# A change to a kernel

A Trainium2 kernel in Tile for eight cores. Each change is traced through the code before it is run; then its result is given, and at the end why.

## The inputs

From the reference program:

~~~python
kernel_name = 'mk_adj_preln_d2_adj_256_b15b07'
~~~

The reference program's inputs, by name, type and shape, before any split over the cores:

~~~text
x: bfloat16 [64, 256, 256]
adj: bfloat16 [64, 256, 256]
L0_gnn_w_se: bfloat16 [3, 256]
L0_gnn_b_se: bfloat16 [3]
L0_gnn_conv1_w: bfloat16 [256, 256, 1]
L0_gnn_bn1_g: bfloat16 [256]
L0_gnn_bn1_b: bfloat16 [256]
L0_gnn_bn1_m: bfloat16 [256]
L0_gnn_bn1_v: bfloat16 [256]
L0_gnn_conv2_w: bfloat16 [256, 256, 17]
L0_gnn_bn2_g: bfloat16 [256]
L0_gnn_bn2_b: bfloat16 [256]
L0_gnn_bn2_m: bfloat16 [256]
L0_gnn_bn2_v: bfloat16 [256]
L0_gnn_w_msg: bfloat16 [256, 256]
L0_gnn_b_msg: bfloat16 [256]
L0_gnn_w_ih: bfloat16 [768, 512]
L0_gnn_b_ih: bfloat16 [768]
L0_gnn_w_hh: bfloat16 [768, 256]
L0_gnn_b_hh: bfloat16 [768]
L1_gnn_weight: bfloat16 [512, 256]
L1_gnn_bias: bfloat16 [256]
~~~

## The kernel

This version passes the check below. Lines that stand in the diff are not repeated here, as marked.

~~~python
import contextlib
from concourse import mybir, bass
from concourse.libnrt import PhysicalAddress, get_dma_mask_from_physical, logical_to_physical_core_id
AF = mybir.ActivationFunctionType
ALU = mybir.AluOpType
BF = mybir.dt.bfloat16
F32 = mybir.dt.float32
# ... lines 8 to 17 stand in the diff
        to = logical_to_physical_core_id(arm.logical - rank, arm.node_id_4)
        pa = PhysicalAddress.from_phys(to, node_id=arm.node_id_4)
        cc.remote_dma(dst[:, rank], src, remote_sem=sem, pid=pa.pnc, routing_id=pa.rid,
                      dma_engine_mask=get_dma_mask_from_physical(arm.pa.phys, to))
        if rank == 0:
            peers = [logical_to_physical_core_id(arm.logical + r, arm.node_id_4) for r in range(8)]
            total = sum(bin(get_dma_mask_from_physical(p, to)).count("1") for p in peers)
            cc.wait_inc(sem, total, acquire=[dst])
class Stream:
    def __init__(self, gen, t0, t1, work, after=(), lag=0.0):
        self.gen, self.t0, self.t1, self.work = gen, t0, t1, work
        self.after, self.lag = after, lag
        self.spent = self.ready = 0.0
        self.end = None
    def due(self):
        return self.t0 + (self.t1 - self.t0) * self.spent / self.work
    def start(self):
        if any(a.end is None for a in self.after):
            return None
        return max([self.ready] + [a.end + self.lag for a in self.after])
def schedule(streams):
    now = 0.0
    live = list(streams)
    while live:
        starts = [(st.start(), st) for st in live]
        starts = [(t, st) for t, st in starts if t is not None]
        now = max(now, min(t for t, _ in starts))
        st = min((x for t, x in starts if t <= now), key=lambda x: x.due())
        try:
            cost, delay = next(st.gen)
            now += cost
            st.spent += cost
            st.ready = now + delay
        except StopIteration:
            st.end = max(st.ready, 0.0)
            live.remove(st)
def chain(*gs):
    for g in gs:
        yield from g
def drain(g):
    for _ in g:
        pass
def kernel(tc, ins, outs):
    nc = tc.nc
# ... lines 62 to 69 stand in the diff
        cst = stack.enter_context(tc.sbuf_pool(name="cst", bufs=1))
        wk = stack.enter_context(tc.sbuf_pool(name="wk", bufs=2))
        ps = stack.enter_context(tc.psum_pool(name="ps", bufs=1))
        ov = stack.enter_context(tc.sbuf_pool(name="ov", bufs=1))
        def mmt(name="mm"):
            return ps.tile([128, 512], F32, name=name, tag="mm", bufs=6)
        def tpt(name="tp"):
            return ps.tile([128, 1024], BF, name=name, tag="tp", bufs=2)
        idn = cst.tile([128, 128], BF, name="idn")
        mhalf = cst.tile([128, 4], F32, name="mhalf")
# ... lines 80 to 86 stand in the diff
            vrow[nm] = 2 * len(vrow) if nm != "b_hh" else 22
        row = 28
        def vload(eng, nm):
            src = ins["L0_gnn_" + nm]
            n = src.shape[0] // 128
            eng.dma_start(out=vec[:, vrow[nm]:vrow[nm] + n], in_=src[:].rearrange("(r p) -> p r", p=128))
        w1 = cst.tile([128, 2, 256], BF, name="w1")
        wse = cst.tile([128, 256], BF, name="wse")
        bse = cst.tile([128, 3], BF, name="bse")
        wm = cst.tile([128, 2, 256], BF, name="wm")
# ... lines 97 to 107 stand in the diff
        vload(nc.scalar, "bn2_v")
        vload(nc.sync, "bn1_v")
        vload(nc.scalar, "bn2_g")
        xload(nc.sync, 4, 8)
        nc.scalar.dma_start(out=w1[:], in_=ins["L0_gnn_conv1_w"][:, :, :].rearrange("(t p) i k -> p t (i k)", p=128))
        vload(nc.sync, "bn1_g")
        nc.sync.dma_start(out=w2[:], in_=ins["L0_gnn_conv2_w"][:, :, :])
        vload(nc.scalar, "bn1_m")
        vload(nc.scalar, "bn1_b")
        xload(nc.sync, 8, 16)
        for p in range(0, NP, 2):
            nc.sync.dma_start(out=adj_sb[:, p:p + 2].rearrange("p a t d -> p (a t) d"), in_=ar[:, 4 * p:4 * p + 8, :])
        nc.gpsimd.memset(idn[:], 0.0)
        nc.gpsimd.affine_select(out=idn[:], in_=idn[:], compare_op=ALU.not_equal, fill=1.0, base=0,
                                pattern=[[-1, 128]], channel_multiplier=1)
        nc.gpsimd.memset(mhalf[:], -0.5)
        nc.gpsimd.memset(wse[:], 0.0)
        nc.gpsimd.memset(brow[:], 0.0)
        nc.scalar.dma_start(out=wse[0:3, :], in_=ins["L0_gnn_w_se"][:, :])
        for nm in ("bn2_m", "bn2_b", "b_ih", "b_hh"):
            vload(nc.gpsimd, nm)
        nc.scalar.dma_start(out=bse[:], in_=ins["L0_gnn_b_se"][:].unsqueeze(0).to_broadcast([128, 3]))
# ... lines 130 to 148 stand in the diff
        P1 = tc.manual_schedule(engines={PE, mybir.EngineType.SP, mybir.EngineType.DVE, mybir.EngineType.Pool, mybir.EngineType.Activation})
        P1.__enter__()
        bnv = cst.tile([128, 4], F32, name="bnv")
        sc = cst.tile([128, 4], F32, name="sc")
        bi = cst.tile([128, 4], F32, name="bi")
        sco = cst.tile([128, 1], F32, name="sco")
        vT = cst.tile([128, 32], F32, name="vT")
        brz = cst.tile([128, 4], F32, name="brz")
# ... lines 157 to 163 stand in the diff
            nc.gpsimd.tensor_tensor(bnv[:], bnv[:], mhalf[:], op=ALU.pow)
            yield
            nc.vector.tensor_tensor(sc[:], bnv[:], vec[:, 4:8], op=mult)
            nc.vector.tensor_copy(sco[:], sc[:, bass.ds(ot + 2, 1)])
            yield
            nc.vector.tensor_tensor(bi[:], sc[:], vec[:, 8:12], op=mult)
            nc.vector.tensor_tensor(bi[:], vec[:, 12:16], bi[:], op=sub)
# ... lines 171 to 215 stand in the diff
            else:
                nc.vector.tensor_copy(o, i)
        def wtrans(dst, src, nk, no, engs):
            for k0 in range(nk):
                tp = tpt()
                for o in range(no):
                    nc.tensor.transpose(tp[:, o * 128:(o + 1) * 128], src[:, o, k0 * 128:(k0 + 1) * 128], idn[:])
                copy(engs[k0 % len(engs)], dst[:, k0, :], tp[:, 0:no * 128])
                yield 0.066 * no, 0.2
        w1T = cst.tile([128, 2, 256], BF, name="w1T")
        wmT = cst.tile([128, 2, 256], BF, name="wmT")
        wsT = cst.tile([128, 2, 4], BF, name="wsT")
        wihT = cst.tile([128, 4, 768], BF, name="wihT")
        whhT = cst.tile([128, 2, 768], BF, name="whhT")
        def ln_stats(src, t0, nt):
            st = wk.tile([128, 4, 6], F32, name="st")
            mv = wk.tile([128, 4, 2], F32, name="mv")
            rs = wk.tile([128, 4], F32, name="rs")
            for t in range(nt):
                nc.vector.bn_stats(st[:, t, :], src[:, t0 + t, :])
            for t in range(nt):
                nc.vector.bn_aggr(mv[:, t, :], st[:, t, :])
            nc.vector.tensor_scalar(rs[:, 0:nt], mv[:, 0:nt, 1], EPS, None, op0=add)
            nc.gpsimd.tensor_tensor(rs[:, 0:nt], rs[:, 0:nt], mhalf[:, 0:nt], op=ALU.pow)
            return mv, rs
        def ln_apply(src, dst, t0, nt, mv, rs, pool_tiles=(), act_tiles=()):
            if pool_tiles or act_tiles:
                nm = wk.tile([128, 4], F32, name="nm")
                nc.vector.scalar_tensor_tensor(nm[:, 0:nt], mv[:, 0:nt, 0], -1.0, rs[:, 0:nt], op0=mult, op1=mult)
            for t in range(nt):
                if t in pool_tiles:
                    nc.gpsimd.tensor_scalar(dst[:, t, :], src[:, t0 + t, :], rs[:, t:t + 1], nm[:, t:t + 1],
                                            op0=mult, op1=add)
                elif t in act_tiles:
                    nc.scalar.activation(dst[:, t, :], src[:, t0 + t, :], AF.Identity, scale=rs[:, t:t + 1], bias=nm[:, t:t + 1])
                else:
                    nc.vector.tensor_scalar(dst[:, t, :], src[:, t0 + t, :], mv[:, t, 0:1], rs[:, t:t + 1], op0=sub, op1=mult)
        hT = cst.tile([128, 2, NS * 256], BF, name="hT")
# ... lines 254 to 260 stand in the diff
            for i in range(2):
                for t in range(4):
                    nc.tensor.transpose(tp[:, i * 512 + t * 128:i * 512 + (t + 1) * 128], xn[:, t, i * 128:(i + 1) * 128], idn[:])
            nc.scalar.activation(hT[:, :, p * 512:(p + 1) * 512], tp[:].rearrange("p (i n) -> p i n", i=2), AF.Relu)
            yield 0.5, 1.3
            for o in range(2):
                acc = mmt()
                for k in range(2):
# ... lines 269 to 294 stand in the diff
            sp = mmt("sp")
            for j in range(8):
                c = (h * 8 + j) * 128
                for k in range(2):
                    nc.tensor.matmul(sp[:, j * 4:j * 4 + 4], hT[:, k, c:c + 128], wsT[:, k, :],
                                     start=(j == 0 and k == 0), stop=(j == 7 and k == 1), skip_group_check=True)
            s32 = wk.tile([128, 8, 3], F32, name="s32")
            nc.vector.tensor_tensor(s32[:], sp[:, 0:32].rearrange("p (j c) -> p j c", c=4)[:, :, 0:3],
                                    bse[:].unsqueeze(1).to_broadcast([128, 8, 3]), op=add)
            hl = wk.tile([128, 8, 8], BF, name="hl")
            sq = wk.tile([128, 8, 3], F32, name="sq")
            nsq = wk.tile([128, 8], F32, name="nsq")
            nc.vector.tensor_copy(hl[:, :, 0:3], s32[:])
            nc.vector.tensor_tensor(hl[:, :, 3:6], s32[:], hl[:, :, 0:3], op=sub)
            nc.vector.tensor_tensor(sq[:], s32[:], s32[:], op=mult)
            nc.vector.tensor_reduce(nsq[:], sq[:], axis=mybir.AxisListType.X, op=add, negate=True)
            nc.vector.tensor_copy(hl[:, :, 6], nsq[:])
            nc.vector.tensor_tensor(hl[:, :, 7], nsq[:], hl[:, :, 6], op=sub)
            hv = hl[:].rearrange("p (s t) c -> p s t c", t=2)
            for t in range(2):
                R = SR[:, h, t, :, :]
                nc.gpsimd.tensor_copy(R[:, :, 0:6], hv[:, :, t, 0:6])
                nc.gpsimd.tensor_copy(R[:, :, 6:9], hv[:, :, t, 0:3])
                nc.gpsimd.tensor_copy(R[:, :, 9:11], hv[:, :, t, 6:8])
                nc.gpsimd.memset(R[:, :, 11:13], 1.0)
            for s in range(4):
                Lt = SL[:, h, s, :, 32 * s:32 * s + 13]
                nc.gpsimd.tensor_scalar(Lt[:, :, 0:3], hv[:, s, :, 0:3], 2.0, None, op0=mult)
                nc.gpsimd.tensor_scalar(Lt[:, :, 3:9], hv[:, s, :, 0:6], 2.0, None, op0=mult)
                nc.gpsimd.memset(Lt[:, :, 9:11], 1.0)
                nc.gpsimd.tensor_copy(Lt[:, :, 11:13], hv[:, s, :, 6:8])
            yield 0.45, 5.0
            tp = tpt()
            for t in range(2):
                nc.tensor.transpose(tp[:, t * 128:(t + 1) * 128], SR[:, h, t, :, :].rearrange("p s c -> p (s c)"), idn[:])
            nc.vector.tensor_copy(SRT[:, h, :], tp[:, 0:256])
            tp = tpt()
            for s in range(4):
                for t in range(2):
                    c = (s * 2 + t) * 128
                    nc.tensor.transpose(tp[:, c:c + 128], SL[:, h, s, t, :], idn[:])
            nc.vector.tensor_copy(SLT[:, 4 * h:4 * h + 4, :, :].rearrange("p s t m -> p (s t m)"), tp[:])
            yield 0.66, 1.2
        def adjt(p):
            tp = tpt()
            for s in range(2):
                for m in range(2):
                    for n in range(2):
                        c = s * 512 + m * 256 + n * 128
                        nc.tensor.transpose(tp[:, c:c + 128], adj_sb[:, p, s * 2 + n, m * 128:(m + 1) * 128], idn[:])
# ... lines 345 to 350 stand in the diff
                b = 2 * p + s
                dp = mmt("dp")
                for m in range(2):
                    nc.tensor.matmul(dp[:, m * 256:(m + 1) * 256], SLT[:, b, m, :], SRT[:, b // 4, :],
                                     start=(m == 0), stop=(m == 1), skip_group_check=True)
                nc.scalar.activation(AT[:, s, :, :].rearrange("p m n -> p (m n)"), dp[:], AF.Exp)
                nc.vector.tensor_tensor(AT[:, s], AT[:, s], adjT[:, b], op=mult)
                mg = mmt("mg")
                for m in range(2):
                    o = mg[:, m * 256:(m + 1) * 256]
                    for k in range(2):
                        c = b * 256 + m * 128
                        nc.tensor.matmul(o, hT[:, k, c:c + 128], wmT[:, k, :], start=(m == 0 and k == 0), stop=(m == 1 and k == 1),
                                         skip_group_check=True)
                nc.vector.tensor_tensor(msg[:, s], mg[:].rearrange("p (m d) -> p m d", m=2),
                                        bmb[:].unsqueeze(1).to_broadcast([128, 2, 256]), op=add)
                mf = msg[:, s].rearrange("p m d -> p (m d)")
                nc.vector.tensor_scalar(mf, mf, 0.0, None, op0=ALU.max)
                yield 0.8, 0.0 if s == 0 else 2.5
            for d in range(2):
                xp = mmt("xp")
                for s in range(2):
                    for m in range(2):
                        nc.tensor.matmul(xp[:, s * 256:(s + 1) * 256], msg[:, s, m, d * 128:(d + 1) * 128], AT[:, s, m, :],
                                         start=(s == 0 and m == 0), stop=(s == 1 and m == 1), skip_group_check=True)
                copy(nc.scalar, xnT[:, d, p * 512:(p + 1) * 512], xp[:])
# ... lines 377 to 440 stand in the diff
        CC = {}
        def cc_of(g):
            if g not in CC:
                if g - 1 in CC:
                    CC[g - 1][0].__exit__(None, None, None)
                ctx = tc.collective(replica_groups=GROUPS, shared_outs=[e[:] for e in every[GRP[g][0]:GRP[g][1]]], sems=GRP[g][1] - GRP[g][0],
                                    alternate_barrier_sems=True)
                CC[g] = (ctx, ctx.__enter__())
# ... lines 449 to 454 stand in the diff
            xnp_ = [(wihT, 2 + k, xnT[:, k, N]) for k in range(2)]
            xcp = [(wihT, k, xcf[:, k, N]) for k in range(2)]
            gT = wk.tile([128, 2, 512], BF, name="gT")
            for j, b in enumerate(grp):
                GT[b] = (gT, j)
            def gate(c0, parts):
                acc = mmt()
                n = len(parts)
                for j, (wt, kt, rhs) in enumerate(parts):
                    nc.tensor.matmul(acc[:, 0:w], wt[:, kt, c0:c0 + 128], rhs, start=(j == 0), stop=(j == n - 1))
                return acc[:, 0:w]
            def tmp(name, dt=BF, tag=None):
                return wk.tile([128, 512], dt, name=name, tag=tag or name)[:, 0:w]
            for o in range(2):
                pr = gate(o * 128, hp + xnp_ + xcp)
                r = tmp("r")
                nc.scalar.activation(r, pr, AF.Sigmoid, bias=brz[:, o:o + 1])
                yield 1.58 * len(grp) / 2, 0.0
                pg = gate(512 + o * 128, hp)
                q = tmp("q")
                nc.vector.scalar_tensor_tensor(q, pg, vT[:, bhh + 4 + o:bhh + 5 + o], r, op0=add, op1=mult)
                pn = gate(512 + o * 128, xnp_ + xcp)
                npre = tmp("npre", F32, "f32")
                nc.vector.tensor_tensor(npre, pn, q, op=add)
                nn = tmp("nn")
# ... lines 480 to 488 stand in the diff
                yield 1.58 * len(grp) / 2, 0.0 if o == 0 else 3.0 if len(grp) == 2 else 2.4
        def post(b):
            gT, j = GT[b]
            g = 0 if b < GRP[0][1] else 1
            cc = cc_of(g)
            sem = cc.sems[b - GRP[g][0]]
            tp = tpt()
            for t in range(2):
                for o in range(2):
                    nc.tensor.transpose(tp[:, t * 256 + o * 128:t * 256 + (o + 1) * 128],
# ... lines 499 to 505 stand in the diff
            for i in range(2):
                for t in range(2):
                    nc.tensor.transpose(tp[:, i * 256 + t * 128:i * 256 + (t + 1) * 128], xn[:, t, i * 128:(i + 1) * 128], idn[:])
            h2 = wk.tile([128, 2, 256], BF, name="h2", bufs=2, tag="h2s")
            nc.scalar.activation(h2[:].rearrange("p i n -> p (i n)"), tp[:, 0:512], AF.Relu)
            yield 0.26, 1.0
            pp = mmt()
            for m in range(2):
                for k in range(2):
                    nc.tensor.matmul(pp[:, m * 256:(m + 1) * 256], h2[:, k, m * 128:(m + 1) * 128],
                                     wl1[:, 2 + k, :], start=(m == 0 and k == 0), stop=(m == 1 and k == 1), skip_group_check=True)
            pb = wk.tile([128, 2, 256], BF, name="pb")
            nc.scalar.activation(pb[:].rearrange("p m f -> p (m f)"), pp[:], AF.Copy)
            po = mmt()
            for n in range(2):
                o = po[:, n * 256:(n + 1) * 256]
                nc.tensor.matmul(o, e0[:], brow[:], start=(n == 0), stop=False, skip_group_check=True)
                for k in range(2):
                    nc.tensor.matmul(o, h2[:, k, n * 128:(n + 1) * 128], wl1[:, k, :], start=False, stop=False, skip_group_check=True)
            yield 1.31, 0.0
            for n in range(2):
                o = po[:, n * 256:(n + 1) * 256]
                for m in range(2):
                    nc.tensor.matmul(o, adjT[:, b, m, n * 128:(n + 1) * 128], pb[:, m, :], start=False,
                                     stop=(n == 1 and m == 1), skip_group_check=True)
            res = wk.tile([128, 512], BF, name="res", bufs=3)
            nc.vector.scalar_tensor_tensor(res[:], po[:], 0.0, x1[:].rearrange("p t d -> p (t d)"), op0=ALU.max, op1=add)
            ev = every[b]
            send_to_rank0(tc, cc, sem, ev[:], res[:])
            dst = out[:, :, :].rearrange("(r b) (t p) d -> p r (b t) d", r=8, p=128)[:, :, 2 * b:2 * b + 2]
            with tc.If(spid == 0):
                for r in range(8):
                    nc.sync.dma_start(out=dst[:, r], in_=ev[:, r].rearrange("p (j d) -> p j d", d=256))
            yield 0.53, 0.0
        def wst():
            tp = tpt()
            for k in range(2):
# ... lines 543 to 550 stand in the diff
        h2_, h3_ = head(2), head(3)
        next(h0)
        next(v)
        next(h1)
        drain(tr)
        next(v)
        next(h0)
        next(h1)
        next(h0)
        next(cw)
        drain(v)
        next(cw)
        next(h1)
        next(h0)
        next(h2_)
        next(cw)
# ... lines 567 to 587 stand in the diff
        p = [S(post(0), 50, 52, 2.4, [g0]), S(post(1), 52, 54, 2.4, [g0])]
        p += [S(post(2), 92, 98, 2.4, [g1, *p]), S(post(3), 97, 103, 2.4, [g1, *p])]
        g2 = S(gates([4, 5]), 86, 96, 9.5, [cB, g1, *p[:2]], 1.5)
        g3 = S(gates([6]), 96, 101, 4.75, [g2])
        g4 = S(gates([7]), 101, 106, 4.75, [g3])
        p += [S(post(4), 95, 98, 2.4, [g2, *p[:2]]), S(post(5), 96, 99, 2.4, [g2, *p[:2]])]
        p += [S(post(6), 97, 99, 2.4, [g3, *p[:2]])]
        p += [S(post(7), 98, 100, 2.4, [g4, *p[:2]])]
        schedule([pre, tw, xB, preB, aT, m0, m1, w, cA, cB, g0, g1, g2, g3, g4, *p])
        CC[1][0].__exit__(None, None, None)
~~~

## The check

Each version is built for the chip and then run in the instruction-level simulator with its race detector on. The run must end, and the outputs must be finite and agree with the reference within bounds. A version can fail by a data race, a semaphore race, a deadlock, NaN or inf, wrong values, a read of memory that it has not written, or a refusal by the build. The simulator fills memory that was never written with NaN and refuses most reads of bytes that still belong to an earlier tile. Tile gives a tile its slot at its first write; tiles of one tag take their slots in the order in which the code first writes them, while other ready work may be reordered; a deadlock over slots is found when the kernel is built.

## Change 1, to the kernel above

~~~diff
--- before.py
+++ after.py
@@ -8,10 +8,10 @@
 EPS = 1e-5
 ARMS = 512
 GROUPS = [list(range(8))]
-O_W2, O_ADJ, O_US, O_A, O_WH, O_B, O_UG, O_XC = 0, 0, 8704, 13824, 29056, 32768, 48000, 88960
+O_W2, O_IH, O_HH, O_US, O_X, O_D, O_E, O_UG, O_XC = 0, 0, 6144, 9216, 16384, 25088, 35968, 45760, 103104
 def input_shard_spec():
     sh = ("core_a", "core_b", "hbm")
-    return {"x": (sh, None, None), "adj": (sh, None, None), "L0_gnn_conv2_w": ("core_a", None, None)}
+    return {"x": (sh, None, None), "adj": (sh, None, None), "L0_gnn_conv2_w": ("core_a", "hbm", None)}
 def send_to_rank0(tc, cc, sem, dst, src):
     for arm in tc.SwitchCoreId([mybir.EngineType.Pool], n=ARMS):
         rank = arm.logical % 8
@@ -62,8 +62,8 @@
     x, adj, out = ins["x"], ins["adj"], outs[0]
     NS = 8
     NP = NS // 2
-    L = 68
-    M = L - 1
+    U = 34
+    L = 8 * U
     sub, add, mult = ALU.subtract, ALU.add, ALU.mult
     PE = mybir.EngineType.PE
     with contextlib.ExitStack() as stack:
@@ -80,7 +80,7 @@
         x_sb = cst.tile([128, 16, 256], BF, name="x_sb")
         xr = x[:, :, :].rearrange("b (t p) d -> p (b t) d", p=128)
         ar = adj[:, :, :].rearrange("b (t p) d -> p (b t) d", p=128)
-        w2 = ov.tile([128, 256, 17], BF, name="w2", offset=O_W2)
+        w2 = ov.tile([128, 128, 17], BF, name="w2", offset=O_W2)
         vec = cst.tile([128, 32], BF, name="vec")
         vrow = {}
         for nm in ("bn1_v", "bn2_v", "bn1_g", "bn2_g", "bn1_m", "bn2_m", "bn1_b", "bn2_b", "b_ih", "b_hh"):
@@ -97,11 +97,12 @@
         adj_sb = ov.tile([128, NP, 4, 256], BF, name="adj_sb", offset=O_XC)
         bmb = cst.tile([128, 256], BF, name="bmb")
         brow = cst.tile([128, 256], BF, name="brow")
-        wih = ov.tile([128, 6, 512], BF, name="wih", offset=O_ADJ)
-        whh = ov.tile([128, 6, 256], BF, name="whh", offset=O_WH)
+        wih = ov.tile([128, 6, 512], BF, name="wih", offset=O_IH)
+        whh = ov.tile([128, 6, 256], BF, name="whh", offset=O_HH)
         wl1 = cst.tile([128, 4, 256], BF, name="wl1")
-        SL = cst.tile([128, 2, 4, 2, 128], BF, name="SL")
-        SR = cst.tile([128, 2, 2, 4, 32], BF, name="SR")
+        SLR = cst.tile([128, 2560], BF, name="SLR", tag="xnT")
+        SL = SLR[:, 0:2048].rearrange("p (h s t m) -> p h s t m", h=2, s=4, t=2)
+        SR = SLR[:, 2048:2560].rearrange("p (h t s c) -> p h t s c", h=2, t=2, s=4)
         def xload(eng, a, b):
             eng.dma_start(out=x_sb[:, a:b, :], in_=xr[:, a:b, :])
         xload(nc.sync, 0, 4)
@@ -130,19 +131,18 @@
         nc.sync.dma_start(out=wm[:], in_=ins["L0_gnn_w_msg"][:, :].rearrange("(t p) i -> p t i", p=128))
         nc.sync.dma_start(out=bmb[:], in_=ins["L0_gnn_b_msg"][:].unsqueeze(0).to_broadcast([128, 256]))
         nc.sync.dma_start(out=brow[0:1, :], in_=ins["L1_gnn_bias"][:].unsqueeze(0))
-        nc.vector.memset(SL[:], 0.0)
-        nc.vector.memset(SR[:], 0.0)
+        nc.vector.memset(SLR[:], 0.0)
         def late_loads():
             nc.sync.dma_start(out=wih[:], in_=ins["L0_gnn_w_ih"][:, :].rearrange("(t p) i -> p t i", p=128))
             nc.sync.dma_start(out=whh[:], in_=ins["L0_gnn_w_hh"][:, :].rearrange("(t p) i -> p t i", p=128))
             nc.sync.dma_start(out=wl1[:], in_=ins["L1_gnn_weight"][:, :].rearrange("(t p) i -> p t i", p=128))
-        X = [ov.tile([128, 4, 2, 4, L], BF, name="X%d" % h, offset=(O_A, O_B)[h]) for h in range(2)]
-        DD = [ov.tile([128, 4, 2, 4, L], BF, name="DD%d" % h, offset=(O_A, O_B)[h] + 4352) for h in range(2)]
-        DQ = [ov.tile([128, 4, 2, 4, L], BF, name="DQ%d" % h, offset=(O_A, O_B)[h] + 8704) for h in range(2)]
-        D2 = [ov.tile([128, 2, 2, 4, L], BF, name="D2%d" % h, offset=(O_A, O_B)[h] + 13056) for h in range(2)]
+        X = [ov.tile([128, 2, 4, L], BF, name="X%d" % h, offset=O_X + 4352 * h) for h in range(2)]
+        D = ov.tile([128, 2, 10, L], BF, name="D", offset=O_D)
+        E = ov.tile([128, 2, 9, L], BF, name="E", offset=O_E)
         for h in range(2):
-            nc.gpsimd.memset(X[h][:, :, :, :, 0:2], 0.0)
-            nc.gpsimd.memset(X[h][:, :, :, :, 66:68], 0.0)
+            xv = X[h][:].rearrange("p e q (r u) -> p (e q r) u", u=U)
+            nc.gpsimd.memset(xv[:, :, 0:1], 0.0)
+            nc.gpsimd.memset(xv[:, :, U - 1:U], 0.0)
         e0 = cst.tile([128, 128], BF, name="e0")
         nc.gpsimd.memset(e0[:], 0.0)
         nc.gpsimd.memset(e0[0:1, :], 1.0)
@@ -157,7 +157,7 @@
         bih, bhh = vrow["b_ih"], vrow["b_hh"]
         pid = nc.vector.partition_id()
         spid = nc.sync.snap(nc.sync.partition_id())
-        g4 = nc.vector.snap((pid % 4) * 4)
+        g8 = nc.vector.snap((pid % 4 // 2) * 8)
         ot = nc.vector.snap(pid // 4)
         def vectors():
             nc.vector.tensor_scalar(bnv[:], vec[:, 0:4], EPS, None, op0=add)
@@ -171,45 +171,51 @@
             nc.vector.tensor_copy(vT[:, bih:28], vec[:, bih:28])
             nc.vector.tensor_tensor(brz[:], vec[:, bih:bih + 4], vec[:, bhh:bhh + 4], op=add)
             yield
-        US = ov.tile([128, 10, 2, 128], BF, name="US", offset=O_US)
-        CUT = (0, 2, 6, 10)
-        UG = [ov.tile([128, 8, 256 * (b - a)], BF, name="UG%d" % q, offset=O_UG + 4096 * a) for q, (a, b) in enumerate(zip(CUT, CUT[1:]))]
-        SLOT = (6, 7, 8, 9, 3, 1, 2, 4, 0, 5)
+        US = ov.tile([128, 28, 128], BF, name="US", offset=O_US)
+        CUT = (0, 3, 9, 19, 28)
+        UG = [ov.tile([128, 8, 128 * (b - a)], BF, name="UG%d" % q, offset=O_UG + 2048 * a) for q, (a, b) in enumerate(zip(CUT, CUT[1:]))]
+        SLOT = (16, 19, 22, 25, 9, 3, 6, 12, 0, 15)
         def cweights():
-            w2c = wk.tile([128, 256, 4], BF, name="w2c", tag="gT")
-            w2t = wk.tile([128, 256], BF, name="w2t", tag="pb")
-            nc.vector.tensor_scalar(w2c[:], w2[:, :, bass.ds(g4, 4)], sco[:, 0:1], None, op0=mult)
+            w2c = wk.tile([128, 128, 8], BF, name="w2c", tag="gT")
+            w2t = wk.tile([128, 128], BF, name="w2t", tag="pb")
+            nc.vector.tensor_scalar(w2c[:], w2[:, :, bass.ds(g8, 8)], sco[:, 0:1], None, op0=mult)
             nc.vector.tensor_scalar(w2t[:], w2[:, :, 16], sco[:, 0:1], None, op0=mult)
             yield
             tp = tpt()
-            for k in range(4):
-                for i in range(2):
-                    c = (k * 2 + i) * 128
-                    nc.tensor.transpose(tp[:, c:c + 128], w2c[:, i * 128:(i + 1) * 128, k], idn[:])
-            yield
-            nc.vector.tensor_copy(US[:, 6:10].rearrange("p k i o -> p (k i o)"), tp[:])
-            nc.vector.tensor_tensor(US[:, 1:3], US[:, 6:8], US[:, 8:10], op=add)
-            nc.vector.tensor_tensor(US[:, 0], US[:, 1], US[:, 2], op=add)
-            nc.vector.tensor_tensor(US[:, 3:5], US[:, 6:10:2], US[:, 7:10:2], op=add)
-            tp = tpt()
-            for i in range(2):
-                nc.tensor.transpose(tp[:, i * 128:(i + 1) * 128], w2t[:, i * 128:(i + 1) * 128], idn[:])
-            nc.scalar.activation(US[:, 5].rearrange("p i o -> p (i o)"), tp[:, 0:256], AF.Copy)
-            with tc.collective(replica_groups=GROUPS, shared_outs=[u[:] for u in UG], sems=3, alternate_barrier_sems=True) as cc:
-                for q in range(3):
+            for k in range(8):
+                nc.tensor.transpose(tp[:, k * 128:(k + 1) * 128], w2c[:, :, k], idn[:])
+            yield
+            nc.vector.tensor_copy(US[:, 16:28].rearrange("p (k x) o -> p x k o", x=3)[:, 0:2],
+                                  tp[:].rearrange("p (x k o) -> p x k o", x=2, k=4))
+            tp = tpt()
+            nc.tensor.transpose(tp[:, 0:128], w2t[:], idn[:])
+            nc.scalar.activation(US[:, 15], tp[:, 0:128], AF.Copy)
+            c6 = US[:, 16:28].rearrange("p (a x) o -> p a x o", x=6)
+            c3 = US[:, 0:15].rearrange("p (a x) o -> p a x o", x=3)
+            nc.vector.tensor_tensor(c3[:, 1:3, 0:2], US[:, 16:22].rearrange("p (a x) o -> p a x o", x=3)[:, :, 0:2],
+                                    US[:, 22:28].rearrange("p (a x) o -> p a x o", x=3)[:, :, 0:2], op=add)
+            nc.vector.tensor_tensor(US[:, 0:2], US[:, 3:5], US[:, 6:8], op=add)
+            nc.vector.tensor_tensor(c3[:, 0:3, 2], c3[:, 0:3, 0], c3[:, 0:3, 1], op=add)
+            nc.vector.tensor_tensor(c3[:, 3:5, 0:2], c6[:, :, 0:2], c6[:, :, 3:5], op=add)
+            nc.vector.tensor_tensor(c3[:, 3:5, 2], c3[:, 3:5, 0], c3[:, 3:5, 1], op=add)
+            t3 = US[:, 16:28].rearrange("p (a x) o -> p a x o", x=3)
+            nc.vector.tensor_tensor(t3[:, :, 2], t3[:, :, 0], t3[:, :, 1], op=add)
+            with tc.collective(replica_groups=GROUPS, shared_outs=[u[:] for u in UG], sems=4, alternate_barrier_sems=True) as cc:
+                for q in range(4):
                     a, b = CUT[q], CUT[q + 1]
-                    cc.remote_dma_broadcast_einops(UG[q][:], US[:, a:b].rearrange("p k i o -> p (k i o)"),
+                    cc.remote_dma_broadcast_einops(UG[q][:], US[:, a:b].rearrange("p k o -> p (k o)"),
                                                    remote_sem=cc.sems[q], repeat="R p f -> S p R f")
-                for q in range(3):
+                for q in range(4):
                     cc.wait_inc(cc.sems[q], 16, acquire=[UG[q][:]])
-            hold = ov.tile([128, 8], BF, name="hold", offset=O_ADJ)
-            nc.vector.tensor_copy(hold[:], US[:, 4, 0, 0:8])
+            hold = ov.tile([128, 8], BF, name="hold", offset=O_IH)
+            nc.vector.tensor_copy(hold[:], US[:, 27, 0:8])
             late_loads()
             yield
-        def wmat(m, g, i, o):
-            q = max(j for j in range(3) if CUT[j] <= SLOT[m])
-            c = (SLOT[m] - CUT[q]) * 256 + i * 128
-            return UG[q][:, 4 * o + g, c:c + 128]
+        def wmat(m, x, v, i, o):
+            sl = SLOT[m] + x
+            q = max(j for j in range(4) if CUT[j] <= sl)
+            c = (sl - CUT[q]) * 128
+            return UG[q][:, 4 * o + 2 * v + i, c:c + 128]
         def copy(eng, o, i):
             if eng is nc.scalar:
                 nc.scalar.activation(o, i, AF.Copy)
@@ -254,7 +260,7 @@
         def head(p):
             mv, rs = ln_stats(x_sb, 4 * p, 4)
             yield
-            xn = wk.tile([128, 4, 256], BF, name="xn")
+            xn = wk.tile([128, 4, 256], BF, name="xn", tag="f32")
             ln_apply(x_sb, xn, 4 * p, 4, mv, rs, pool_tiles=(3,), act_tiles=(2,) if p < 2 else ())
             yield
             tp = tpt()
@@ -269,26 +275,43 @@
                     nc.tensor.matmul(acc[:], w1T[:, k, o * 128:(o + 1) * 128], hT[:, k, p * 512:(p + 1) * 512],
                                      start=(k == 0), stop=(k == 1))
                 s0 = 2 * (p % 2)
-                nc.scalar.activation(X[p // 2][:, :, o, s0:s0 + 2, 2:66],
-                                     acc[:].rearrange("p (s t q) -> p q s t", s=2, q=4), AF.Relu,
+                nc.scalar.activation(X[p // 2][:].rearrange("p e q (i s u) -> p (e q) i s u", i=2, s=4)[:, :, o, s0:s0 + 2, 1:33],
+                                     acc[:].rearrange("p (s u r) -> p r s u", s=2, r=8), AF.Relu,
                                      bias=bi[:, o:o + 1], scale=sc[:, o:o + 1])
             yield 1.05, 1.5
         def xform(h):
-            def v(t, q, a, b):
-                w = t[h][:, q, :, :, a:b]
-                if len(w.shape) == 4:
-                    return w
-                return w.rearrange("p q i s t -> p q (i s t)") if b - a == L else w.rearrange("p q i s t -> p q (i s) t")
-            ev, od, lo, hi = slice(0, 4, 2), slice(1, 4, 2), slice(0, 2), slice(2, 4)
-            nc.vector.tensor_tensor(v(DD, ev, 0, L), v(X, ev, 0, L), v(X, od, 0, L), op=sub)
-            nc.vector.tensor_tensor(v(DD, 3, 0, M), v(X, 0, 1, L), v(X, 3, 0, M), op=sub)
-            nc.gpsimd.tensor_tensor(v(D2, 0, 0, L), v(X, 1, 0, L), v(X, 3, 0, L), op=sub)
-            nc.gpsimd.tensor_tensor(v(D2, 1, 0, M), v(X, 1, 1, L), v(X, 3, 0, M), op=sub)
-            nc.vector.tensor_tensor(v(DD, 1, 0, L), v(X, 2, 0, L), v(X, 1, 0, L), op=sub)
-            nc.vector.tensor_tensor(v(DQ, lo, 0, M), v(DD, lo, 0, M), v(DD, hi, 0, M), op=sub)
-            nc.vector.tensor_tensor(v(DQ, hi, 0, M), v(DD, lo, 1, L), v(DD, hi, 0, M), op=sub)
+            V, G = nc.vector, nc.gpsimd
+            xt = X[h]
+            def nx(t, a, n):
+                f = t[:].rearrange("p e q n -> p (e q n)")[:, a * L + 1:(a + n) * L + 1]
+                return f.rearrange("p (a n) -> p a n", a=n)
+            def bc(ap, n):
+                return ap.unsqueeze(1).to_broadcast([128, n, L])
+            def tt(eng, o, a, b):
+                eng.tensor_tensor(o, a, b, op=sub)
+            def ee(eng, a, b):
+                tt(eng, E[:, 0, a - 1:b - 1], D[:, 0, a:b], D[:, 1, a:b])
+                n = (b - a) * L - 1
+                de, do, eo = (t.rearrange("p a n -> p (a n)") for t in (D[:, 0], D[:, 1], E[:, 1]))
+                tt(eng, eo[:, (a - 1) * L:(a - 1) * L + n], de[:, a * L + 1:a * L + 1 + n], do[:, a * L:a * L + n])
+            tt(V, E[:, 0, 0], xt[:, 0, 3], xt[:, 1, 3])
+            tt(V, E[:, 1, 0:1], nx(xt, 3, 1), xt[:, 1, 3:4])
+            tt(G, D[:, :, 4], xt[:, :, 1], xt[:, :, 3])
+            tt(V, D[:, :, 2], xt[:, :, 2], xt[:, :, 3])
+            ee(V, 2, 3)
+            tt(V, D[:, 0, 3:6:2], xt[:, 1, 0:2], bc(xt[:, 0, 3], 2))
+            tt(V, D[:, 1, 3:6:2], nx(xt, 0, 2), bc(xt[:, 1, 3], 2))
+            tt(G, D[:, :, 0], xt[:, :, 0], xt[:, :, 1])
+            tt(G, D[:, :, 1], xt[:, :, 2], xt[:, :, 1])
+            ee(V, 3, 6)
+            yield
+            tt(V, D[:, :, 6:8], D[:, :, 0:2], D[:, :, 2:4])
+            tt(V, D[:, 0, 8:10], D[:, 1, 0:2], D[:, 0, 2:4])
+            tt(V, D[:, 1, 8:10], nx(D, 0, 2), D[:, 1, 2:4])
+            ee(V, 6, 10)
+            yield
         adjT = cst.tile([128, NS, 2, 256], BF, name="adjT")
-        xnT = cst.tile([128, 2, NS * 256], BF, name="xnT")
+        XN = []
         SLT = cst.tile([128, NS, 2, 128], BF, name="SLT")
         SRT = cst.tile([128, 2, 256], BF, name="SRT")
         def sprep(h):
@@ -345,6 +368,9 @@
             copy(nc.scalar, adjT[:, 2 * p:2 * p + 2, :, :].rearrange("p s m n -> p (s m n)"), tp[:])
             yield 0.53, 1.2
         def mp(p):
+            if not XN:
+                XN.append(cst.tile([128, 2, NS * 256], BF, name="xnT", tag="xnT"))
+            xnT = XN[0]
             AT = wk.tile([128, 2, 2, 256], BF, name="AT", tag="gT")
             msg = wk.tile([128, 2, 2, 256], BF, name="msg", tag="h2")
             for s in range(2):
@@ -377,64 +403,84 @@
             yield 1.05, 0.7
         xcT = ov.tile([128, 2, NS, 256], BF, name="xcT", offset=O_XC)
         def conv(h):
-            def comp(m, dat, extra=None):
+            xv = X[h][:].rearrange("p e q (i s u) -> p e q i s u", i=2, s=4)
+            dv = D[:].rearrange("p e a (i s u) -> p e a i s u", i=2, s=4)
+            evv = E[:].rearrange("p e a (i s u) -> p e a i s u", i=2, s=4)
+            VI = [(v, i) for v in range(2) for i in range(2)]
+            def shared(m, j):
                 acc = mmt()
-                n = 10 if extra is not None else 8
+                odd = xv[:, 1, 3] if j == 0 else dv[:, 1, j + 1]
                 for o in range(2):
-                    a = acc[:, o * 256:(o + 1) * 256]
-                    steps = [(wmat(m, g, i, o), dat[:, i, :, g:g + 64]) for g in range(4) for i in range(2)]
-                    if extra is not None:
-                        steps += [(wmat(9, 0, i, o), extra[:, i, :, 4:68]) for i in range(2)]
-                    for j, (wt, rhs) in enumerate(steps):
-                        nc.tensor.matmul(a, wt, rhs, start=(o == 0 and j == 0), stop=(o == 1 and j == n - 1), skip_group_check=True)
+                    for n, (v, i) in enumerate(VI):
+                        nc.tensor.matmul(acc[:, o * 128:(o + 1) * 128], wmat(m, 2, v, i, o), odd[:, i, :, v:v + 32],
+                                         start=(o == 0 and n == 0), stop=(o == 1 and n == 3), skip_group_check=True)
+                return acc[:, 0:256]
+            def comp(m, j, tap16=False):
+                acc = mmt()
+                for o in range(2):
+                    for e in range(2):
+                        for n, (v, i) in enumerate(VI):
+                            nc.tensor.matmul(acc[:, o * 256 + e * 128:o * 256 + (e + 1) * 128], wmat(m, e, v, i, o), evv[:, e, j, i, :, v:v + 32],
+                                             start=(o == 0 and e == 0 and n == 0), stop=(not tap16 and o == 1 and e == 1 and n == 3),
+                                             skip_group_check=True)
+                    if tap16:
+                        for i in range(2):
+                            nc.tensor.matmul(acc[:, o * 256:(o + 1) * 256], wmat(9, 0, 0, i, o), xv[:, :, m, i, :, 2:34].rearrange("p e s u -> p e s u"),
+                                             start=False, stop=(o == 1 and i == 1), skip_group_check=True)
                     if o == 0:
-                        yield 0.131 * n, 0.0
+                        yield 0.53 + 0.26 * tap16, 0.0
                 return acc
-            def t3(t):
-                return t[:].rearrange("p (o n) -> p o n", o=2)
-            p11 = yield from comp(8, X[h][:, 3])
+            def s2(t):
+                return t.rearrange("p (o n) -> p o n", o=2)
+            def small(name):
+                return wk.tile([128, 256], BF, name=name, bufs=1)
+            e11 = wk.tile([128, 256], F32, name="e11", bufs=1)
+            nc.scalar.activation(e11[:], shared(8, 0), AF.Copy)
+            p11 = yield from comp(8, 0)
             s11 = wk.tile([128, 512], F32, name="s11", tag="f32")
             for o in range(2):
                 nc.scalar.activation(s11[:, o * 256:(o + 1) * 256], p11[:, o * 256:(o + 1) * 256], AF.Identity, bias=bi[:, 2 + o:3 + o])
-            yield 1.05, 0.0
-            p10 = yield from comp(5, DD[h][:, 2])
-            z0 = wk.tile([128, 512], BF, name="z0", bufs=1)
-            nc.vector.tensor_tensor(z0[:], p10[:], s11[:], op=add)
-            yield 1.05, 0.0
-            p12 = yield from comp(6, DD[h][:, 3])
-            z1 = wk.tile([128, 512], BF, name="z1", bufs=1)
-            nc.vector.tensor_tensor(z1[:], p12[:], s11[:], op=add)
-            yield 1.05, 0.0
-            hv = hT[:, :, h * 1024:(h + 1) * 1024].rearrange("p o (s t q) -> p o q s t", s=4, q=4)
-            ws = []
-            def winit(c, sx):
-                w = wk.tile([128, 512], BF, name="w", bufs=4)
-                for o in range(2):
-                    wo = w[:, o * 256:(o + 1) * 256].rearrange("p (s t) -> p s t", s=4)
-                    so = sx[:, o * 256:(o + 1) * 256].rearrange("p (s t) -> p s t", s=4)
-                    nc.gpsimd.tensor_tensor(wo, so, hv[:, o, c], op=add)
-                ws.append(w)
-            p01 = yield from comp(4, D2[h][:, 0])
-            s01 = wk.tile([128, 512], BF, name="s01", bufs=1)
-            nc.scalar.activation(s01[:], p01[:], AF.Copy)
-            winit(0, s01)
-            winit(1, s01)
-            yield 1.05, 0.0
-            p21 = yield from comp(7, D2[h][:, 1])
-            s21 = wk.tile([128, 512], BF, name="s21", bufs=1)
-            nc.scalar.activation(s21[:], p21[:], AF.Copy)
-            winit(2, s21)
-            winit(3, s21)
-            yield 1.05, 0.0
-            for c, zx in enumerate((z0, z1, z0, z1)):
-                w = ws[c]
-                nc.vector.tensor_tensor(w[:], w[:], zx[:], op=add)
-                acc = yield from comp(c, DQ[h][:, c], X[h][:, c])
+            yield 1.1, 0.0
+            z, ea = [], []
+            for m, j in ((5, 1), (6, 2)):
+                t = small("ea%d" % j)
+                nc.vector.tensor_tensor(t[:], shared(m, j), e11[:], op=add)
+                ea.append(t)
+                p = yield from comp(m, j)
+                t = wk.tile([128, 512], BF, name="z%d" % j, bufs=1)
+                nc.vector.tensor_tensor(t[:], p[:], s11[:], op=add)
+                z.append(t)
+                yield 1.1, 0.0
+            hv = hT[:, :, h * 1024:(h + 1) * 1024].rearrange("p o (n e q) -> p o q e n", e=2, q=4)
+            ws, ec = [], []
+            for m, j in ((4, 3), (7, 4)):
+                ed = shared(m, j)
+                for k in range(2):
+                    t = small("ec%d" % (2 * (j - 3) + k))
+                    nc.vector.tensor_tensor(t[:], ed, ea[k][:], op=add)
+                    ec.append(t)
+                p = yield from comp(m, j)
+                sx = wk.tile([128, 512], BF, name="sx", bufs=2)
+                nc.scalar.activation(sx[:], p[:], AF.Copy)
+                for k in range(2):
+                    w = wk.tile([128, 512], BF, name="w", bufs=4)
+                    nc.gpsimd.tensor_tensor(w[:].rearrange("p (o e n) -> p o e n", o=2, e=2), sx[:].rearrange("p (o e n) -> p o e n", o=2, e=2),
+                                            hv[:, :, 2 * (j - 3) + k], op=add)
+                    nc.gpsimd.tensor_tensor(w[:], w[:], z[k][:], op=add)
+                    ws.append(w)
+                yield 1.1, 0.0
+            for c in range(4):
+                ed = shared(c, 5 + c)
+                w, t = ws[c], ec[c]
+                nc.vector.tensor_tensor(t[:], ed, t[:], op=add)
+                wv = w[:].rearrange("p (o e n) -> p o e n", o=2, e=2)
+                nc.vector.tensor_tensor(wv, wv, s2(t[:]).unsqueeze(2).to_broadcast([128, 2, 2, 128]), op=add)
+                acc = yield from comp(c, 5 + c, True)
                 y = wk.tile([128, 512], BF, name="y")
                 nc.vector.tensor_tensor(y[:], acc[:], w[:], op=add)
-                nc.scalar.activation(xcT[:, :, 4 * h:4 * h + 4].rearrange("p o s (t q) -> p q o s t", q=4)[:, c],
-                                     y[:].rearrange("p (o s t) -> p o s t", o=2, s=4), AF.Relu)
-                yield 1.31, 0.0
+                nc.scalar.activation(xcT[:, :, 4 * h:4 * h + 4].rearrange("p o s (u e q) -> p q o e (s u)", e=2, q=4)[:, c],
+                                     y[:].rearrange("p (o e n) -> p o e n", o=2, e=2), AF.Relu)
+                yield 1.33, 0.0
         xcf = xcT[:].rearrange("p o s n -> p o (s n)")
         every = [ov.tile([128, 8, 512], BF, name="ev%d" % b, offset=8192 * b) for b in range(NS)]
         GT = {}
@@ -449,6 +495,7 @@
             return CC[g][1]
         GRP = ((0, 2), (2, 8))
         def gates(grp):
+            xnT = XN[0]
             w = 256 * len(grp)
             N = slice(grp[0] * 256, grp[0] * 256 + w)
             hp = [(whhT, k, hT[:, k, N]) for k in range(2)]
@@ -480,9 +527,9 @@
                 nc.scalar.activation(nn, npre, AF.Tanh, bias=vT[:, bih + 4 + o:bih + 5 + o])
                 yield 1.58 * len(grp) / 2, 0.0
                 pz = gate(256 + o * 128, hp + xnp_ + xcp)
-                z = tmp("z")
+                z = tmp("z", tag="r")
                 nc.scalar.activation(z, pz, AF.Sigmoid, bias=brz[:, 2 + o:3 + o])
-                d = tmp("d")
+                d = tmp("d", tag="q")
                 nc.vector.tensor_tensor(d, hT[:, o, N], nn, op=sub)
                 nc.vector.tensor_tensor(d, d, z, op=mult)
                 nc.vector.tensor_tensor(gT[:, o, 0:w], d, nn, op=add)
@@ -499,7 +546,7 @@
                                         gT[:, o, j * 256 + t * 128:j * 256 + (t + 1) * 128], idn[:])
             x1 = wk.tile([128, 2, 256], BF, name="x1", bufs=4)
             nc.vector.tensor_tensor(x1[:], tp[:, 0:512].rearrange("p (t d) -> p t d", t=2), x_sb[:, 2 * b:2 * b + 2, :], op=add)
-            xn = wk.tile([128, 2, 256], BF, name="xn2", bufs=2)
+            xn = wk.tile([128, 2, 256], BF, name="xn2", tag="y")
             ln_apply(x1, xn, 0, 2, *ln_stats(x1, 0, 2))
             yield 0.26, 4.8
             tp = tpt()
@@ -543,8 +590,8 @@
                 nc.tensor.transpose(tp[:, k * 128:(k + 1) * 128], wse[:, k * 128:(k + 1) * 128], idn[:])
             nc.vector.tensor_copy(wsT[:], tp[:, 0:256].rearrange("p (k c) -> p k c", k=2)[:, :, 0:4])
             yield 0.2, 0.4
-        def wrap(f, *a):
-            f(*a)
+        def xformb():
+            drain(xform(1))
             yield 0.0, 0.0
         v, cw, h0, h1 = vectors(), cweights(), head(0), head(1)
         tr = wtrans(w1T, w1, 2, 2, [nc.scalar])
@@ -567,21 +614,23 @@
         next(h1)
         next(h3_)
         next(h2_)
-        xform(0)
+        xf = xform(0)
+        next(xf)
         next(h3_)
+        next(xf)
         P1.__exit__(None, None, None)
         stack.enter_context(tc.manual_schedule(engines={PE}))
         S = Stream
+        cA = S(conv(0), 0, 38, 18.5)
         pre = S(chain(wst(), sprep(0), h2_, h3_), 0, 12, 4.6)
         tw = S(wtrans(wmT, wm, 2, 2, [nc.scalar]), 2, 4, 0.3)
-        xB = S(wrap(xform, 1), 12, 12, 1, [pre])
+        xB = S(xformb(), 32, 32, 1, [pre, cA])
         preB = S(sprep(1), 8, 14, 1.1, [pre])
         aT = S(chain(adjt(0), adjt(1), adjt(2), adjt(3)), 5, 18, 2.2)
-        m0 = S(chain(mp(0), mp(2)), 12, 34, 5.3, [pre, tw])
+        m0 = S(chain(mp(0), mp(2)), 12, 34, 5.3, [pre, preB, tw])
         m1 = S(chain(mp(1), mp(3)), 15, 37, 5.3, [pre, preB, tw])
         w = S(chain(wtrans(whhT, whh, 2, 6, [nc.scalar]), wtrans(wihT, wih, 4, 6, [nc.scalar])), 26, 38, 2.4)
-        cA = S(conv(0), 0, 38, 23)
-        cB = S(conv(1), 38, 86, 23, [cA, xB], 0.0)
+        cB = S(conv(1), 38, 80, 18.5, [cA, xB], 3.0)
         ph2 = [cA, m0, m1, w]
         g0 = S(gates([0, 1]), 39, 50, 9.5, ph2, 1.5)
         g1 = S(gates([2, 3]), 50, 62, 9.5, [g0])
~~~

### Trace

**Step 1. Hunks in order.**
- Offsets and shard spec: `ov` is relaid, and `L0_gnn_conv2_w` gains an "hbm" split on dim 1.
- `U = 34`, `L = 272`; `w2` becomes [128,128,17].
- SL and SR become views of `SLR`, tag "xnT", in `cst` (one slot).
- X, D, E take new shapes; D and E serve both halves.
- `g8` replaces `g4`; US has 28 slots, UG four pieces, the collective four sems.
- `head`: `xn` moves to tag "f32".
- `xform` and `conv` are rewritten with a further even/odd split.
- `xnT` is made inside `mp` through `XN`.
- `gates` and `post`: tags "r", "q", "y" are shared.
- Streams: m0 also waits for preB, xB for cA; cB has lag 3.0.

**Step 2. `ov` layout.** wih spans 0 to 6144, whh to 9216, US 28·128·2 = 7168 to 16384. Two X tiles of 4352 reach 25088, D (10880) 35968, E (9792) 45760. UG takes 28·2048 = 57344 to 103104, and xcT/adj_sb 8192 to 111296. The constants agree, and the only overlaps are w2/hold/wih, adj_sb/xcT and the `every` tiles.

**Step 3. Does it fit?** `ov` is 111296. The `cst` tiles, small ones rounded to 32 bytes: 8192 each for x_sb, hT, adjT, xnT; SLT 4096, SRT 1024, wihT 6144, whhT 3072, wl1 2048, w1/wm/w1T/wmT 4096, wse/bmb/brow 1536, idn/e0 512, the rest 448. That is 55744. `wk`: f32, gT, h2, w and x1 are 4096 each (20480); pb, z1+z2, ec, sx, y, r, q, nn and h2s are 2048 each (18432); res 3072, e11 1024, ea 1024, statistics and sprep scraps 1088. That is 45120. The sum is 212160 against about 208 KiB, the usable figure the Trainium skill gives on its SBUF page. It fits by about 700 bytes.

**Step 4. Who holds which weights?** x is sharded over (core_a, core_b, hbm), and `ot = pid // 4` is core_a. So core_b is `pid % 4 // 2`, giving taps 8v to 8v+7 through `g8`, and hbm is `pid % 2`, the input half. `wmat` reads row `4 * o + 2 * v + i`, the same order. `bass.ds(g8, 8)` ends at 15 at most; tap 16 is separate.

**Step 5. US slots.** Slot 16+3k+x receives tap 4x+k from "(x k o)". c3[1:3,0:2] makes slots 3,4 = W0+W2 and 6,7 = W1+W3. Slots 0,1 are their sums. Slots 2,5,8 come from `c3[:, 0:3, 2]`; 9,10,12,13 from c6 pairs (16+19, 22+25); 11,14 and 18,21,24,27 are x sums; 15 is tap 16. All 28 are written before the send. SLOT m=8→0, 5→3, 6→6, 4→9, 7→12 fits. `wmat` for slot 18 picks piece 2 (9..18), slot 19 piece 3.

**Step 6. Data for the extra level.** Position 8(u−1)+4e+q sits at X[e][q][u], pads at u=0 and 33. For output parity e, the sum is (W0+W1)·odd plus W0·(even−odd), or W1·(even shifted−odd). `shared` uses x=2 on parity 1; `comp` uses E[e]. D rows: 2 = X2−X3; 3 and 5 = X0 and X1 shifted minus X3; 4 = X1−X3; 6..9 = the four second differences. For row 8, e=0 takes D[1,0]−D[0,2], and e=1 takes `nx(D, 0, 2)`−D[1,2]. Each matches its m.

Is an unwritten element read? In `ee`, n = (b−a)L−1 leaves the last u=33 of E[1] blank. Reads are `v:v + 32`, ending at u=32. The shifted read at u=32 takes D's u=33, which comes from X pads in the e=0 rows. No read reaches the blank.

**Step 7. Tap 16 and assembly.** Its rhs is u 2:34, 2·4·32 = 256 columns, matching (e,s,u) of the output. Only the first matmul of each bank has start, so later columns find clear bits and overwrite first, as the PSUM page states for `first_mm`. Stop moves to the last tap-16 matmul. w = sx + residual + z[k], plus ec broadcast over e; c = 2(j−3)+k picks hv and ec alike. The xcT view "(u e q)" inverts the phase split. VectorE adds have at most one PSUM input; the GpSimd adds use SBUF only.

**Step 8. SLR and xnT share one slot.** xnT is first written at the end of mp(0). m0 and m1 both follow preB, so the last SLR transposes stand earlier in PE order. `XN[0]` exists before gates, which follow m0. This closes.

**Step 9. Does tag "f32" deadlock?** Both h2_ and h3_ have taken two steps before the streams, so their xn tiles fill both slots, and s11 of conv(0) waits for h2_'s transposes, which PE meets later. Running `schedule`: wst to 0.2, conv to 0.73, sprep(0) to 1.18 (ready 6.18), conv's s11 to 2.28, tw, z1 at 4.17, adjt(0), z2 at 6.33, sprep's transposes at 6.99, adjt(1), then conv m=4 to 9.15, then h2_.

The mm tiles before h2_ are nine: shared, p11, sp, shared, p10, shared, p12, shared, comp(4). Only p11, p10 and p12 depend on s11. Three of six slots still rotate: e11, s32, ea1, ea2, ec and sx need no s11, and those ready instructions may be reordered past it. So PE reaches h2_'s transposes, xn frees, and s11 is written.

**Step 10. Other shared tags.** xn2 shares "y": posts 0 and 1 may hold both while conv(1) waits, but their transposes come 4.8 or more model units later, of which conv(1) gets none, so no bank is held. z and d reuse r and q after r's and q's readers. adjt(3), due near 14.4, precedes xcT's first write, due past 16.

**Step 11. D, E and `every`.** xB follows cA, and `xformb` overwrites D and E only after conv(0)'s tracked reads. `every[2:8]` (16384 to 65536) covers X, D, E and UG. conv's yields total 16.6, so cB's due stays under 76 while post(2) is due at 92; cB has no delays, so it ends first. `every[0:2]` ends at 16384, exactly at X, and post(0) follows w through g0.

**Step 12. Weighing.** No certain fault appears. The riskiest new access is s11 taking a slot from xn of h2_, closed by the three rotating mm banks and `schedule`'s order. Remaining doubts are the roughly 700 spare bytes and bf16 rounding of third-level differences against unseen bounds. The forecast is a pass.

Verdict before the run: it passes the check (chance of passing: 77 in 100).

### Result

The version passed the check.

## Why change 1 passed

A near version read memory that it had not written, or went out of bounds:

~~~text
concourse.bass_interp.WorkerFailure: Worker process crashed during simulation: 1 (exit code 1), 2 (exit code 1), 3 (exit code 1), 4 (exit code 1), 5 (exit code 1), 6 (exit code 1), 7 (exit code 1), 8 (exit code 1)
Worker 1 raised RuntimeError: Attempt to read data for sbuf tensor D_154 (id: 24) accessed memory that's partially uninitialized
(The other workers' errors are in this exception's `raised`, and on stderr.)
~~~

From that version to this one:

~~~diff
--- before.py
+++ after.py
@@ -292,5 +292,7 @@
             def ee(eng, a, b):
                 tt(eng, E[:, 0, a - 1:b - 1], D[:, 0, a:b], D[:, 1, a:b])
-                tt(eng, E[:, 1, a - 1:b - 1], nx(D, a, b - a), D[:, 1, a:b])
+                n = (b - a) * L - 1
+                de, do, eo = (t.rearrange("p a n -> p (a n)") for t in (D[:, 0], D[:, 1], E[:, 1]))
+                tt(eng, eo[:, (a - 1) * L:(a - 1) * L + n], de[:, a * L + 1:a * L + 1 + n], do[:, a * L:a * L + n])
             tt(V, E[:, 0, 0], xt[:, 0, 3], xt[:, 1, 3])
             tt(V, E[:, 1, 0:1], nx(xt, 3, 1), xt[:, 1, 3:4])
~~~

The easiest place to break is the one-column shift in `ee`. D is filled out of row order, so a shifted read that runs over the end of its last row can meet a row that nobody has written.

The near version used `nx(D, a, b - a)`, whose slice `a * L + 1:(a + n) * L + 1` ends on column 0 of the row after the block. For `ee(V, 2, 3)` that is D[0, 3] column 0, yet `tt(V, D[:, 0, 3:6:2], ...)` comes later. For `ee(V, 3, 6)` it is row 6, first written after the yield. The message names D as partially uninitialized; the first of these two is the likely read.

This version stops at `n = (b - a) * L - 1`, so the last source is column 271 of row b−1. The element it leaves blank, E[1, b−2] column 271, is u=33 of the last segment. `comp` reads `v:v + 32` with v at most 1, so it ends at u=32.

The remaining shifts are safe because their next row exists: `nx(D, 0, 2)` ends in row 2, already written, and the `xt` shifts end in pads set by `nc.gpsimd.memset(xv[:, :, 0:1], 0.0)`.

The rule, that memory never written may as a rule not be read, comes from the check and the message.

On a chip. No chip run of this version is shown, and a pass in the simulator leaves that open.

The trace in hindsight. The forecast was right. Step 6 decided it: it found the blank column of E and closed it with `v:v + 32`. It did not say why `n` is one short, namely that row b of D is still unwritten when `ee(V, 2, 3)` and `ee(V, 3, 6)` run; that half of the risk was left unstated.
Step 11 is false in "covers X, D, E and UG": UG runs from 45760 to 103104, so bytes up to 65536 cover only part of it.
The recounts hold: 111296 + 55744 + 45120 = 212160, about 700 under the usable figure; conv's yields 16.63; nine mm tiles with three held.
Step 4's mapping of hbm to `pid % 2` was inferred. The pass settles the space, the "f32" slot order and, in the simulator only, the bf16 doubt.

To carry over. When a flattened, shifted view crosses row ends in a buffer filled out of row order, check the one element past the last row against the order of the writes. When the shift is cut short instead, check that no later slice reads the element left blank.
